# A change to a kernel

A Trainium2 kernel in raw Bass. Each change is traced through the code before it is run; then its result is given, and at the end why.

## The inputs

From the reference program:

~~~python
kernel_name = 'mk_decoder_postln_d1_seqx_r8_d3d1ed'
~~~

The reference program's inputs, by name, type and shape:

~~~text
x: float32 [64, 64, 256]
ctx_2048: float32 [64, 64, 256]
L0_attn_qkv_w: float32 [768, 256]
L0_attn_qkv_b: float32 [768]
L0_attn_out_w: float32 [256, 256]
L0_attn_out_b: float32 [256]
L0_attn_alibi_slopes: float32 [16]
L0_xattn_Wh: float32 [2, 128, 128]
L0_xattn_wg_w: float32 [256, 256]
L0_xattn_wo_w: float32 [256, 256]
L0_xattn_gn_gamma: float32 [256]
L0_xattn_gn_beta: float32 [256]
L0_ffn_gate_w: float32 [64, 256]
L0_ffn_experts_w1: float32 [64, 176, 256]
L0_ffn_experts_w2: float32 [64, 256, 176]
L0_ffn_shared_gate_up: float32 [704, 256]
L0_ffn_shared_down: float32 [256, 352]
~~~

## The kernel

This version passes the check below. Parts that the changes do not touch are left out, as marked.

~~~python
from contextlib import ExitStack
import math
import numpy as np
import concourse.bass as bass
from concourse import mybir
F32 = mybir.dt.float32
BF16 = mybir.dt.bfloat16
I32 = mybir.dt.int32
U32 = mybir.dt.uint32
ACT = mybir.ActivationFunctionType
ALU = mybir.AluOpType
AX = mybir.AxisListType.X
P = 128
B, S, D = 64, 64, 256
T = B * S
NT = T // P
# ... lines 17 to 19 left out
E, I, K = 64, 176, 6
IC = I // 2
SH = 2 * I
SC = 3
SE = (0, P, SH - P)
BLOCKS = T * K // P + E
FILL = 4
BW = BLOCKS + 8
WS1, WS2 = 4, 8
ROW = D + 3 * K
NOWHERE = 1 << 20
SPARE = BLOCKS - 1
# ... lines 32 to 37 stand in the diff
PER_TILE = {"pt_ready": 2, "pt_evac": 2, "w1_copied": 4, "w2_copied": 4, "h_ready": 2, "gu_ready": 2, "uplace_done": 2, "page_steps": len(PAGE), "y_evac": 4}
IM = 128
IR = I - IM
IQ = 64
W1 = 2 * (IM + IQ)
UW = W1 + 2 * D
QUAD_CREDIT = {"ux_evac": 4, "silu_done": 5, "y_evac": 6}
CREDIT = 6
def decoder_layer(nc, a, out):
    listd = nc.dram_tensor("expert_rows", ((BLOCKS + 1) * P, ROW), F32, kind="Internal").ap()
    yd = nc.dram_tensor("expert_results", (T * K, D), F32, kind="Internal").ap()
    with ExitStack() as ctx:
        def sb(name, shape, dt=F32):
            return ctx.enter_context(nc.sbuf_tensor(name, shape, dt))
        sems = {}
        def sem(name):
            if name not in sems:
                sems[name] = ctx.enter_context(nc.semaphore(name))
            return sems[name]
        def ev(name, t):
            n = PER_TILE.get(name, 1)
            return sem(name), (t + 1 + CREDIT) * n
        def paged(step, t):
            return sem("page_steps"), (t + CREDIT) * len(PAGE) + PAGE.index(step) + 1
        def clipped(name, t):
            return ev(name, min(t, NT - 1) if isinstance(t, int) else t)
        def half(name, t, h):
            return sem(name), (t + CREDIT) * 2 + h + 1
        def credit(eng, *names):
            for name in names:
                eng.sem_inc(sem(name), QUAD_CREDIT.get(name, CREDIT) * PER_TILE.get(name, 1))
        def drain(lags, ways, since, until=None):
            deep = -(-max(l for l, _ in lags) // ways) * ways
            for s in range(NT + since, NT + (deep if until is None else until)):
# ... lines 72 to 88 stand in the diff
                    f(k, u)
            return stage
        def expert_of(group, v):
            return (group & (E - 1)) + ((group >> (4 + 2 * v)) & 3) if v else group & (E - 1)
        def quad(name, q):
            return sem(name), (q + 1 + QUAD_CREDIT[name]) * PER_TILE.get(name, 1)
        def page_evac(q, v):
            return sem("y_evac"), (q + QUAD_CREDIT["y_evac"]) * 4 + v + 1
        def rounds_of(eng, deep=4):
            spared = deep // 2 - 2
            return eng.value_load(looped_n[0:1, spared:spared + 1], min_val=T * K // P // 8 - deep // 2,
                                  max_val=BLOCKS // 8 - deep // 2)
        def quads(eng, lags, looked_up=(), table=None, per=1, top=1 << 12, deep=4, looped=None, begin=None, last=None):
            if looped is None:
                looped = rounds_of(eng, deep)
            def words_of(q):
                return [eng.value_load(table[0:1, bass.ds(q * per + v, 1)], min_val=0, max_val=top - 1) for v in range(per)]
            def run(k_of, wanted, words=None, then=None, lags=lags, is_last=lambda x: False):
                for s in range(2):
                    of_lag = {l: words[l][s] for l in words} if words else {}
                    for n, (l, f) in enumerate(lags):
# ... lines 110 to 121 left out
            for g in range(deep // 2):
                run(lambda x: (x + 2 * g) // 2, lambda x: x + 2 * g >= 0, lags=begin or lags)
            ahead = {}
            for l in sorted({l for l, f in lags if f in looked_up}):
                ahead[l] = []
                for n in range(2 * per):
                    reg = eng.alloc_register()
                    ahead[l].append(reg)
                    eng.reg_load(reg, table[0:1, (deep - l) * per + n:(deep - l) * per + n + 1])
            with eng.Fori(0, looped) as i:
                if looked_up:
                    words = {l: [[eng.snap(ahead[l][r * per + v], min_val=0, max_val=top - 1) for v in range(per)]
                                 for r in range(2)] for l in ahead}
                    def load_ahead(s):
                        for l in ahead:
                            for n in range(s * per, (s + 1) * per):
                                eng.reg_load(ahead[l][n], table[0:1, bass.ds(i * (2 * per) + (deep - l + 2) * per + n, 1)])
                    run(lambda x: i + (deep + x) // 2, lambda x: True, words, load_ahead)
                else:
                    run(lambda x: i + (deep + x) // 2, lambda x: True)
            for g in range(deep // 2):
                run(lambda x: looped + (deep + x + 2 * g) // 2, lambda x: x + 2 * g < 0,
# ... lines 144 to 149 left out
        first_consts = ("ident", "wout", "bout", "bv", "wht", "tri_f")
        kc = "(c p) n -> p c n"
        ident = const("ident", a["ident"], [P, P])
# ... lines 153 to 164 left out
        wg = const("wg", a["wg"].rearrange(kc, p=P), [P, 2, D])
# ... lines 166 to 195 left out
        xtall = part([NT, 2, P])
# ... lines 197 to 215 left out
                 for name in ("ln1", "gn", "ln2", "ln3") for u in range(2)}
        for u in range(2):
            ln["ln3", 2 + u] = ln["gn", u]
            shift["ln3", 2 + u] = shift["gn", u]
        xb = [sb(f"xb{u}", [P, D]) for u in range(2)]
        cbt = [sb(f"cbt{u}", [P, 2, P]) for u in range(2)]
        mxt = [sb(f"mxt{u}", [P, RH, P]) for u in range(2)]
        adiag = sb("adiag", [P, RH, S])
        araw = sb("araw", [P, RH, S])
        afloor = sb("afloor", [P, RH, S])
# ... lines 226 to 232 stand in the diff
        lg = [sb(f"lg{u}", [P, E + 2]) for u in range(2)]
        rest = [sb(f"rest{u}", [P, E + 2]) for u in range(2)]
        chosen = [sb(f"chosen{u}", [P, E], BF16) for u in range(2)]
        topm = [sb(f"topm{u}", [P, 8]) for u in range(2)]
        top = [sb(f"top{u}", [P, 8]) for u in range(2)]
        topi = [sb(f"topi{u}", [P, 8], U32) for u in range(2)]
        ntop = [sb(f"ntop{u}", [P, 1]) for u in range(2)]
        above = sb("above", [P, NT, K])
        wsum, winv = (sb(n, [P, NT]) for n in ("wsum", "winv"))
        pair_ve, pair_rt, pair_nm, pair_rs, pair_sh = ([sb(f"pair_{n}{u}", [P, 2]) for u in range(2)]
                                                       for n in ("ve", "rt", "nm", "rs", "sh"))
        fill, after, offset, need, jump, base, place, current = (
            sb(n, [P, E]) for n in ("fill", "after", "offset", "need", "jump", "base", "place", "current"))
# ... lines 246 to 294 left out
        y6_flat = xtall[:].rearrange("p t c n -> p (t c n)")[:, 0:4 * K * D].rearrange("p (b n) -> p b n", b=4)
        y6 = [y6_flat[:, b, :].rearrange("p (k n) -> p k n", k=K) for b in range(4)]
        psum = ctx.enter_context(nc.psum_tensor("psum", [P, 8, 512], F32))
        def bank(i, n=2):
# ... lines 299 to 302 left out
        ps_pt = bank(5, 4)
# ... lines 304 to 308 left out
        ps_z, ps_w = bank(0), psum[:, 0, D:2 * D].rearrange("p (c n) -> p c n", c=2)
# ... lines 310 to 324 left out
        def slot(buf, t):
            names = "bcd"[:len(buf.shape) - 2]
            spaced = " ".join(names)
            return buf[:, bass.ds(t, 1)].rearrange(f"p a {spaced} -> p (a {names[0]}) {' '.join(names[1:])}")
        def load(eng, dst, src, name):
            eng.dma_start(dst, src).then_inc(sem(name), 16)
# ... lines 331 to 334 left out
        def prime(eng, *names):
            for name in names:
                n = primed[0]
                primed[0] += 1
                eng.dma_start(junk[0:1, n:n + 1], a["ident"][0:1, n:n + 1]).then_inc(sem(name), 16)
        def rows_landed(k, u):
            return sem(f"scatter{u}"), 16 * K * (k + 1)
        def at(stage, t, ways=2):
            stage(t // ways, t % ways)
        def two(stage):
            return lambda k, u: stage(2 * k + u // 2, u % 2)
        primed = [0]
        late_consts = [(t_[:], src) for name, (t_, src) in consts.items()
                       if name not in qkv_consts + bias_consts + first_consts]
        late_consts += [(sdn[:, 0:2, :], a["sdn_t"][0:2 * P, :].rearrange("(c p) n -> p c n", p=P)),
                        (sdn[3 * P - SH:, 2, :], a["sdn_t"][2 * P:, :])]
        n_qkv, n_bias, n_first, n_late = (16 * len(x) for x in (qkv_consts, bias_consts, first_consts, late_consts))
        def load_consts(eng, name, wanted):
            for c in wanted:
                eng.dma_start(consts[c][0][:], consts[c][1]).then_inc(sem(name), 16)
        def settle(eng):
            eng.sem_inc(sem("waits_passed"), 1)
        @block.sync
        def _(sp):
            load_consts(sp, "qkv_consts", qkv_consts[0:1])
            for t in range(2):
                load(sp, xt[t][:], a["x_t"][:, t * P:(t + 1) * P].rearrange("(c p) n -> p c n", p=P), f"xt_ld{t}")
            load_consts(sp, "first_consts", first_consts)
            sp.wait_ge(sem("zeroed"), 4)
            def load_a(k, u):
                t = 2 * k + u
                sp.wait_ge(*ev("xnb_done", t - 2))
                load(sp, xn[u][:], a["x"][rows(2 * k + u), :], f"xn_ld{u}")
            def fill(k, u):
                for i in range(2):
                    sp.dma_start(listd[bass.ds((2 * (2 * k + u) + i) * FILL * P, FILL * P), :]
                                 .rearrange("(h p) n -> p h n", p=P), zeros[:]).then_inc(sem("filled"), 16)
                if isinstance(k, int) and 2 <= 2 * k + u < 6:
                    for dst, src in late_consts[2 * k + u - 2::4]:
                        sp.dma_start(dst, src).then_inc(sem("late_consts"), 16)
            def load_b(k, u):
                t = 2 * k + u
                sp.wait_ge(*ev("a_added", t - 2))
                load(sp, cbt[u][:], a["ctx_t"][:, bass.ds(t * P, P)].rearrange("(c p) n -> p c n", p=P), f"cbt_ld{u}")
            tiles(sp, [(6, load_b), (0, load_a), (0, fill)])
            def load_c(k, u):
                t = 4 * k + u
                sp.wait_ge(*ev("zw_ready", t - 4))
                load(sp, cn[u], a["ctx"][rows(t), :], f"cn_ld{u}")
# ... lines 384 to 390 stand in the diff
            def load_down(e, i):
                sp.dma_start(ring2[:, i, :], a["w_experts"][bass.ds(e, 1), :, W1:UW].rearrange("a p n -> (a p) n"))\
                  .then_inc(sem("w2_ld"), 16)
            def when_free(e, slots, loaded, copied):
                done = sp.value_load(first[0:1, bass.ds(e - slots + 1, 1)], min_val=0, max_val=BLOCKS)
                sp.wait_ge(sem(loaded), 16 * e)
                settle(sp)
                sp.wait_ge(sem(copied), done + 4 * CREDIT)
                settle(sp)
            for e in range(WS2):
                if e:
                    sp.wait_ge(sem("w2_ld"), 16 * e)
                    if e < WS1:
                        sp.wait_ge(sem("w1_ld"), 16 * e)
# ... lines 405 to 407 left out
            sp.wait_ge(sem("tables"), 1)
            word = sp.value_load(order[0:1, 1:2], min_val=0, max_val=(1 << 16) - 1)
            for u in range(4):
                sp.wait_ge(*rows_landed(NT // 4 - 1, u))
            settle(sp)
            for v in range(2, 4):
                page = word >> 8 if v % 2 else word & 255
                sp.dma_start(ur[:, v, :], listd[bass.ds(page * P, P), :]).then_inc(sem("ur_ld0"), 16)
# ... lines 416 to 418 left out
            with sp.Fori(0, (E - WS2) // WS2) as k:
# ... lines 420 to 427 left out
            units = sp.value_load(units_n[0:1, 0:1], min_val=T * K // P // 8, max_val=BLOCKS // 8)
            for u in range(2):
                sp.wait_ge(sem(f"y_out{u}"), units * 64 + 16)
                settle(sp)
            def load_e(k, u):
                t = 4 * k + u
                sp.wait_ge(*ev("es_ready", t - 4))
                load(sp, y6[u].rearrange("p k n -> p (k n)"),
                     yd.rearrange("(t k) n -> t (k n)", k=K)[rows(t), :], f"y6_ld{u}")
            tiles(sp, [(0, load_e)], ways=4)
# ... lines 438 to 444 stand in the diff
            def keep_clock(into, moving, n=1):
                for i in range(n):
                    pe.matmul(into, ident[:], moving, start=True, stop=True)
            def project_v(k, u):
                t = 2 * k + u
                pe.wait_ge(*ev("v_evac", t - 1))
                pe.wait_ge(*ev("ot_evac", t - 3))
                if isinstance(t, int) and t == 1:
                    pe.wait_ge(sem("first_consts"), n_first)
                    for h in range(RH):
# ... lines 455 to 463 left out
            def project_qk(k, u):
                t = 2 * k + u
                pe.wait_ge(*ld("xt_ld", k, u))
                pe.wait_ge(*ev("q_evac", t - 1))
# ... lines 468 to 474 left out
            def prob_transpose(h):
                def stage(k, u):
# ... lines 477 to 480 left out
                    for g in range(4):
                        g2 = 4 * h + g
                        q = pe.transpose(ps_pt[:, g, :], prob[u][:, 2 * g2:2 * g2 + 2, :]
                                         .rearrange("p a s -> p (a s)"), ident[:])
# ... lines 485 to 494 left out
            def scores(k, u):
                t = 2 * k + u
                pe.wait_ge(*ev("q_evac", t))
# ... lines 498 to 500 left out
                if not isinstance(t, int) or t > 6:
# ... lines 502 to 510 left out
            def out_transpose(k, u):
# ... lines 512 to 514 left out
                for c in range(2):
                    q = pe.transpose(ps_ot[:, c, :], on[u][:, c * P:(c + 1) * P], ident[:])
# ... lines 517 to 528 left out
            def b_transpose(k, u):
# ... lines 530 to 533 left out
                for c in range(2):
                    q = pe.transpose(ps_bt[:, c, :], xb[u][:, c * P:(c + 1) * P], ident[:])
                q.then_inc(sem("xbt_ready"), 1)
            def b_mix(k, u):
# ... lines 538 to 540 left out
                if isinstance(t, int) and t == 0:
                    pe.wait_ge(sem("m2_done"), 1)
                for h in range(RH):
                    q = pe.matmul(ps_bm[:, h, :], m2[:, h, :], slot(xtall, t)[:, h, :], start=True, stop=True)
                q.then_inc(sem("mxt_ready"), 1)
            def b_scores(k, u):
                t = 2 * k + u
                pe.wait_ge(*ev("mxt_evac", t))
                pe.wait_ge(*ld("cbt_ld", k, u))
                pe.wait_ge(*clipped("s_read", t + 6))
                pe.wait_ge(*ev("a_kept", t - 1))
                for h in range(RH):
                    for b in range(2):
                        own = slice(b * S, (b + 1) * S)
                        q = pe.matmul(ps_a[own, h, :], cbt[u][:, h, own], mxt[u][:, h, own], start=True, stop=True)
# ... lines 556 to 561 stand in the diff
            at(b_mix, NT - 7)
            at(scores, NT - 1)
            at(prob_transpose(0), NT - 2)
            at(out_transpose, NT - 3)
            at(prob_transpose(1), NT - 2)
            pe.wait_ge(*ev("s_read", NT - 1))
            at(out_project, NT - 4)
            at(attend, NT - 2)
            at(b_scores, NT - 7)
            at(b_transpose, NT - 5)
            at(b_mix, NT - 6)
            at(prob_transpose(0), NT - 1)
            at(out_transpose, NT - 2)
            at(out_project, NT - 3)
            at(prob_transpose(1), NT - 1)
            at(out_project, NT - 2)
            at(attend, NT - 1)
            at(b_scores, NT - 6)
# ... lines 580 to 621 stand in the diff
                pe.wait_ge(*ev("z_evac", t))
                pe.wait_ge(*ev("gn_done", t - 1))
                for h in range(RH):
                    q = pe.matmul(ps_co[:, h * P:(h + 1) * P], zt[u][:, h, :], wh[:, h, :], start=True, stop=True)
                q.then_inc(sem("co_ready"), 1)
            def c_transpose(k, u):
                t = 2 * k + u
                pe.wait_ge(*ev("gn_done", t))
                pe.wait_ge(*ev("yt_done", t - 1))
                for c in range(2):
                    q = pe.transpose(ps_ct[:, c, :], ln["gn", u][5][:, c * P:(c + 1) * P], ident[:])
                q.then_inc(sem("ct_ready"), 1)
            def c_project(k, u):
                t = 2 * k + u
                pe.wait_ge(*ev("gt_done", t))
                pe.wait_ge(*ev("xsh_done", t - 4))
                for c in range(2):
                    q = pe.matmul(ps_cr, gt[u][:, c, :], wo[:, c, :], start=c == 0, stop=c == 1)
                q.then_inc(sem("cr_ready"), 1)
            def x2_transpose(k, u):
# ... lines 642 to 644 left out
                for c in range(2):
                    q = pe.transpose(ps_x2t[:, c, :], row[u][:, c * P:(c + 1) * P], ident[:])
# ... lines 647 to 660 left out
            def shared_up(g):
                ps = (ps_g, ps_u)[g]
                def stage(k, u):
                    t = 2 * k + u
                    if g == 0:
                        pe.wait_ge(*ev("x2t_evac", t))
                        pe.wait_ge(*ev("sg_done", t - 1))
                    else:
                        pe.wait_ge(*ev("sh_done", t - 1))
                    for m in range(SC):
                        for c in range(2):
                            col = g * SH + SE[m]
                            q = pe.matmul(ps[:, m, :], sgu[:, c, col:col + P], x2t[u][:, c, :],
                                          start=c == 0, stop=c == 1)
                    q.then_inc(sem("gu_ready"), 1)
                return stage
            def shared_down(k, u):
                t = 2 * k + u
                pe.wait_ge(*ev("sh_done", t))
                pe.wait_ge(*ev("xsh_done", t - 1))
                pe.wait_ge(*clipped("ln2_sum", t + 3))
# ... lines 682 to 690 stand in the diff
            at(c_out, 1)
            at(c_z_gate, 2, 4)
            at(c_project, 0)
            at(c_transpose, 1)
            at(c_out, 2)
            at(c_z_gate, 3, 4)
            at(c_project, 1)
            at(x2_transpose, 0, 4)
            at(c_transpose, 2)
            at(router, 0)
            at(c_out, 3)
            at(c_z_gate, 4, 4)
            at(ranks, 0)
            at(c_project, 2)
            at(x2_transpose, 1, 4)
            at(c_transpose, 3)
            at(router, 1)
            at(c_out, 4)
            at(shared_up(0), 0)
# ... lines 710 to 716 stand in the diff
            pe.matmul(ps_start, tri_f[0:E, 0:E], pages_of, start=True, stop=True)
            pe.matmul(ps_cum, pages_of, tri_f[0:E, 0:E + 1], start=True, stop=True).then_inc(sem("cum_ready"), 1)
            shared_up(0)((NT - 1) // 2, (NT - 1) % 2)
            pe.wait_ge(sem("own_b_done"), 1)
            for h in range(2):
                pe.matmul(ps_exp[h * E:(h + 1) * E, :], ones_f[0:E, :], before_b, start=True, stop=True)
            pe.matmul(ps_first, starts, own_b, start=True, stop=True).then_inc(sem("first_ready"), 1)
            shared_up(1)((NT - 1) // 2, (NT - 1) % 2)
            pe.wait_ge(sem("page_list_done"), 2)
            pe.matmul(ps_page, page_list, own_b, start=True, stop=True).then_inc(sem("page_ready"), 1)
# ... lines 727 to 731 left out
            keep_clock(ps_hm[:, 0:D], bout[:], 4)
            shared_down((NT - 1) // 2, (NT - 1) % 2)
            keep_clock(ps_hm[:, 0:D], bout[:], 6)
# ... lines 735 to 759 left out
            def b_up(k, u):
# ... lines 761 to 764 left out
                if isinstance(k, int) and q == 0:
# ... lines 766 to 779 left out
            def b_x_t(k, u):
# ... lines 781 to 783 left out
                for v in range(4):
                    for c in range(2):
                        m = pe.transpose(ps_ux[:, v // 2, (2 * (v % 2) + c) * P:(2 * (v % 2) + c + 1) * P],
                                         ur[:, 4 * u + v, c * P:(c + 1) * P], ident[:])
                m.then_inc(sem("ux_ready"), 1)
            quads(pe, [(1, b_x_t), (4, b_down), (2, b_up)], looped=page_rounds, last={b_down: b_down_last})
            def sum_results(k, u):
# ... lines 791 to 793 left out
                for j in range(K):
                    m = pe.matmul(ps_sum[u], ident[:], y6[u][:, j, :], start=j == 0, stop=j == K - 1)
                m.then_inc(sem("es_ready"), 1)
            tiles(pe, [(0, sum_results)], ways=4)
        @block.scalar
        def _(act):
# ... lines 800 to 802 left out
            credit(act, "v_evac", "ln1_done", "gn_done", "ln2_done", "ln3_done", "q_evac", "exp_done", "pt_evac", "ot_evac", "xbt_evac", "z_evac", "w_evac", "yt_done",
                   "x2t_evac", "lg_evac", "ntop_done", "above_done", "tope_done", "th_done",
# ... lines 805 to 809 left out
            def load_xt(k, u):
                t = 2 * k + u
                if not isinstance(t, int) or t >= 2:
# ... lines 813 to 819 left out
            def apply1(k, u):
                act.wait_ge(*ev("xb_kept", 2 * k + u - 2))
                act.wait_ge(*ev("xbt_ready", 2 * k + u - 2))
                norm_apply("ln1", 2 * k + u, u, ln["ln1", u][0][:], xb[u][:])
            def q_evac(k, u):
# ... lines 825 to 829 left out
                q.then_inc(sem("q_evac"), 1)
# ... lines 831 to 834 left out
            def pt_evac(h):
                def stage(k, u):
# ... lines 837 to 840 left out
                    act.activation(pt[u][:, 4 * h:4 * h + 4, :], ps_pt, ACT.Copy).then_inc(sem("pt_evac"), 1)
                return stage
            def v_evac(k, u):
# ... lines 844 to 846 left out
                if isinstance(t, int) and t == 1:
# ... lines 848 to 853 left out
                                       ps_v[own].rearrange("p b (g d) -> p b g d", d=HD), ACT.Copy)
                q.then_inc(sem("v_evac"), 1)
            def ot_evac(k, u):
                t = 2 * k + u
                act.wait_ge(*ev("ot_ready", t))
                act.wait_ge(*ev("r_ready", t - 2))
                for c in range(2):
                    q = act.activation(ot[u][:, c, :], ps_ot[:, c, :], ACT.Identity, bias=bv[:, c:c + 1])
                q.then_inc(sem("ot_evac"), 1)
            def xbt_evac(k, u):
# ... lines 864 to 869 stand in the diff
            at(q_evac, NT - 1)
            at(xbt_evac, NT - 6)
            at(v_evac, NT - 1)
            at(pt_evac(0), NT - 2)
            at(pt_evac(1), NT - 2)
            at(apply1, NT - 5)
            at(ot_evac, NT - 3)
            at(exps, NT - 1)
            at(xbt_evac, NT - 5)
            at(pt_evac(0), NT - 1)
            at(ot_evac, NT - 2)
            at(pt_evac(1), NT - 1)
            at(apply1, NT - 4)
            at(apply1, NT - 3)
# ... lines 884 to 892 stand in the diff
                t = 2 * k + u
# ... lines 894 to 904 stand in the diff
                act.wait_ge(*ev("pair_rstd", t - 2))
                act.activation(pair_rt[u][:], pair_ve[u][:], ACT.Sqrt).then_inc(sem("pair_root"), 1)
            def pair_root(k, u):
                pair_sqrt(2 * k + u, u)
            def group_apply(k, u):
                t = 2 * k + u
                act.wait_ge(*ev("ct_ready", t - 2))
                act.wait_ge(*ev("pair_done", t))
                act.activation(ln["gn", u][5][:], ps_co, ACT.Identity, bias=pair_sh[u][:, 0:1],
                               scale=pair_rs[u][:, 0:1]).then_inc(sem("gn_done"), 1)
            def apply2(k, u):
                t = 4 * k + u
                if isinstance(t, int) and t >= NT - 2:
                    pair_sqrt(t + 2, u % 2)
                if not isinstance(k, int) or k > 0:
                    act.wait_ge(*rows_landed(k - 1, u))
                act.wait_ge(*ev("xsh_done", t - 4))
                act.activation(row[u][:, D + K:D + 2 * K], slot(places, t), ACT.Copy)
# ... lines 923 to 926 left out
            def scale_shift(k, u):
                t = 2 * k + u
                act.wait_ge(*ev("ct_ready", t))
                act.wait_ge(*ev("gt_done", t - 2))
                for c in range(2):
                    q = act.activation(yt[u][:, c, :], ps_ct[:, c, :], ACT.Identity, bias=beta[:, c:c + 1],
# ... lines 933 to 939 left out
            def lg_evac(k, u):
# ... lines 941 to 943 left out
                act.activation(lg[u][:, 0:E], ps_lg, ACT.Copy).then_inc(sem("lg_evac"), 1)
# ... lines 945 to 949 left out
            def above_top(k, u):
                t = 4 * k + u
                act.wait_ge(*ev("ntop_done", t))
                act.activation(slot(above, t), top[u % 2][:, 0:K], ACT.Exp, bias=ntop[u % 2][:])
                act.activation(row[u][:, D + 2 * K:ROW], top[u % 2][:, 0:K], ACT.Exp, bias=ntop[u % 2][:])\
                   .then_inc(sem("above_done"), 1)
            def top6_float(k, u):
                t = 4 * k + u
                act.wait_ge(*ev("topi_done", t))
                act.activation(row[u][:, D:D + K], topi[u % 2][:, 0:K], ACT.Copy).then_inc(sem("tope_done"), 1)
            def th_g(k, u):
                t = 2 * k + u
                act.wait_ge(*half("gu_ready", t, 0))
                act.wait_ge(*ev("sg_done", t - 2))
                act.activation(th[u], ps_g, ACT.Tanh, scale=0.5).then_inc(sem("th_done"), 1)
            def exp_table(k, u):
                act.preload_act_table(ACT.Exp)
# ... lines 967 to 990 stand in the diff
            at(top6_negative, 0)
            at(above_top, 0, 4)
            at(top6_float, 0, 4)
            sqrt_table(0, 0)
            at(pair_root, 3)
            at(apply2, 1, 4)
# ... lines 997 to 1011 stand in the diff
            act.wait_ge(sem("tables"), 1)
            def load_rows(k, u, *pages_of_two):
                q = 2 * k + u
                if isinstance(k, int) and q == 0:
                    for v in range(4):
                        act.wait_ge(*rows_landed(NT // 4 - 1, v))
                act.wait_ge(*ev("ux_ready", q - 2))
                act.wait_ge(*ev("uplace_done", q - 2))
                settle(act)
                for v in range(2 if isinstance(k, int) and q == 0 else 4):
# ... lines 1022 to 1057 left out
            tiles(act, [(0, root3), (1, apply3), (1, store_e)], ways=4)
# ... lines 1059 to 1061 left out
        def _(pool):
# ... lines 1063 to 1066 left out
            for h in range(2):
                pool.dma_start(junk[0:1, 12 + h:13 + h], a["ident"][0:1, h:h + 1]).then_inc(sem(f"y_out{h}"), 16)
# ... lines 1069 to 1071 left out
            def rstd(name, col, ways=2):
                def stage(k, u):
                    t = ways * k + u
# ... lines 1075 to 1078 left out
                    pool.wait_ge(*ev(name + "_done", t - ways))
                    pool.tensor_tensor(rs[:], ve[:], mhalf[:], ALU.pow)
                    nm, sh_ = shift[name, u]
                    pool.tensor_tensor(nm[:], mv[:, 0:1], minus[:], ALU.mult).then_inc(sem(name + "_pow"), 1)
                    pool.wait_ge(*ev(name + "_pow", t))
                    pool.tensor_tensor(sh_[:], nm[:], rs[:], ALU.mult).then_inc(sem(name + "_rstd"), 1)
# ... lines 1085 to 1090 left out
            tiles(pool, [(0, add_bias), (2, rstd("ln1", 0))])
# ... lines 1092 to 1113 left out
            pool.drain()
        @block.vector
        def _(dve):
# ... lines 1117 to 1127 left out
            credit(dve, "uweight_done", "k_evac", "s_read", "max_done", "centred", "rinv_done", "o_norm", "ln1_sum",
                   "ln1_stat", "ln1_mv", "mxt_evac", "gn_stat", "gn_mv", "gt_done",
# ... lines 1130 to 1134 left out
            for h in range(H):
                q = dve.scalar_tensor_tensor(bias[:, h, :], rel[:], slopes[:, h:h + 1], causal[:], ALU.mult, ALU.add)
# ... lines 1137 to 1140 left out
            def norm_stats(name, t, u, src, ways=2):
                norm_sums(name, t, u, src)
                norm_mean(name, t, u, ways)
            def norm_sums(name, t, u, src):
                dve.bn_stats(ln[name, u][1][:], src).then_inc(sem(name + "_stat"), 1)
            def norm_mean(name, t, u, ways=2):
                _, st, mv, _, _, _ = ln[name, u]
                dve.wait_ge(*ev(name + "_stat", t))
                dve.wait_ge(*ev(name + "_done", t - ways))
# ... lines 1150 to 1156 left out
            def o_norm(k, u):
# ... lines 1158 to 1160 left out
                dve.tensor_tensor(on[u][:].rearrange("p (h d) -> p h d", h=H),
                                  ps_o.rearrange("p (h d) -> p h d", d=VD)[:, :, 0:HD],
                                  rinv[u][:].unsqueeze(2).to_broadcast([P, H, HD]), ALU.mult)\
                   .then_inc(sem("o_norm"), 1)
            def k_evac(k, u):
# ... lines 1166 to 1168 left out
                for m in range(2):
                    q = dve.scalar_tensor_tensor(kt[u][:, m, :, :], ps_k[m].unsqueeze(1).to_broadcast([P, 2, P]),
                                                 bqk[:, 2 + m:3 + m], kpar[:].unsqueeze(2).to_broadcast([P, 2, P]),
                                                 ALU.add, ALU.mult)
# ... lines 1173 to 1197 left out
            def keep_x1(k, u):
                t = 2 * k + u
                dve.wait_ge(*ev("ln1_done", t))
                dve.tensor_copy(slot(xall, t), xb[u][:]).then_inc(sem("xb_kept"), 1)
            def mxt_evac(k, u):
                t = 2 * k + u
                dve.wait_ge(*ev("mxt_ready", t))
                dve.wait_ge(*ev("a_added", t - 2))
                dve.tensor_copy(mxt[u][:], ps_bm).then_inc(sem("mxt_evac"), 1)
            def keep_a(k, u):
                t = 2 * k + u
                dve.wait_ge(*ev("a_added", t))
                dve.wait_ge(*ev("a_kept", t - 1))
                if isinstance(t, int) and t == 0:
# ... lines 1212 to 1214 left out
            tiles(dve, [(1, softmax), (0, k_evac), (4, residual1), (2, o_inverse), (7, keep_a), (4, sums1), (2, o_norm), (6, mxt_evac),
                        (4, mean1), (6, keep_x1)], until=0)
# ... lines 1217 to 1252 left out
            dve.wait_ge(sem("late_consts"), n_late)
            dve.wait_ge(sem("ad_ready"), 1)
            dve.tensor_tensor(araw[:], ps_ad, decay[:], ALU.mult).then_inc(sem("araw_done"), 1)
# ... lines 1256 to 1258 left out
            for b in range(2):
                half_ = slice(b * S, (b + 1) * S)
                dve.scalar_tensor_tensor(abd[half_, :, half_], araw[half_, :, :], -1.0, afloor[half_, :, :],
                                         ALU.mult, ALU.max)\
                   .then_inc(sem("abd_done"), 1)
            dve.wait_ge(sem("first_consts"), n_first)
            dve.scalar_tensor_tensor(tri[:], ident[:], float(CHOSEN), tri_f[:], ALU.mult, ALU.add).then_inc(sem("zeroed"), 1)
# ... lines 1266 to 1274 left out
            dve.tensor_scalar(current[:], iota_e[:, 0:E], float(P), None, ALU.mult).then_inc(sem("pages_begun"), 1)
            dve.wait_ge(sem("pages_begun"), 1)
            dve.wait_ge(sem("zeroed"), 5)
            def pair_in(name, col, ahead):
                def stage(k, u):
                    t = 4 * k + u
                    own = (u + ahead) % 2
                    mv = ln[name, u % 2][2]
                    dve.wait_ge(*ev(name + "_mv", t))
                    dve.wait_ge(*ev("pair_root", t + ahead - 2))
                    dve.tensor_scalar(pair_ve[own][:, col:col + 1], mv[:, 1:2], (GN_EPS, LN_EPS)[col], None, ALU.add)\
                       .then_inc(sem(name + "_ve"), 1)
                    dve.wait_ge(*ev("pair_done", t + ahead - 2))
                    dve.tensor_scalar(pair_nm[own][:, col:col + 1], mv[:, 0:1], -1.0, None, ALU.mult)\
# ... lines 1289 to 1297 left out
            def pair_product(t, u):
# ... lines 1299 to 1301 left out
                dve.tensor_tensor(pair_sh[u][:], pair_nm[u][:], pair_rs[u][:], ALU.mult).then_inc(sem("pair_done"), 1)
            def pair_shift(k, u):
                pair_product(4 * k + u, u % 2)
            def group_sums(k, u):
                t = 2 * k + u
                dve.wait_ge(*ev("co_ready", t))
                norm_sums("gn", t, u, ps_co)
            def group_mean(k, u):
                norm_mean("gn", 2 * k + u, u)
            def gated(k, u):
                t = 2 * k + u
# ... lines 1313 to 1319 stand in the diff
                dve.wait_ge(*ev("cr_ready", t))
                dve.wait_ge(*ev("ln2_done", t - 2))
                dve.tensor_tensor(r[:], ps_cr, slot(xall, t), ALU.add).then_inc(sem("ln2_sum"), 1)
            def sums2(k, u):
                t = 2 * k + u
                dve.wait_ge(*ev("ln2_sum", t))
                norm_sums("ln2", t, u, ln["ln2", u][0][:])
            def mean2(k, u):
                norm_mean("ln2", 2 * k + u, u)
            def top6(k, u):
                t = 2 * k + u
                dve.wait_ge(*ev("lg_evac", t))
# ... lines 1332 to 1359 left out
            def page_need(k, u):
                dve.wait_ge(*ev("rank_read", 2 * k + u))
                dve.tensor_scalar(need[:], after[:], float(P), float(P), ALU.is_gt, ALU.mult).then_inc(sem("page_steps"), 1)
            def page_start(k, u):
                t = 2 * k + u
                dve.wait_ge(*paged("need", t))
                dve.tensor_tensor_scan(pages[u][:], ones_f[:], need[:], pages[1 - u][:, E - 1:E], ALU.mult, ALU.add)                   .then_inc(sem("page_steps"), 1)
            def page_filled(k, u):
                dve.tensor_tensor(fill[:], after[:], need[:], ALU.subtract).then_inc(sem("page_steps"), 1)
            def page_beyond(k, u):
                if isinstance(k, int) and NT - 3 <= 2 * k + u <= NT - 2:
# ... lines 1371 to 1373 left out
                dve.scalar_tensor_tensor(jump[:], offset[:], float(CHOSEN + P), pages[u][:], ALU.is_ge, ALU.mult)                   .then_inc(sem("page_steps"), 1)
            def page_taken(k, u):
                t = 2 * k + u
                dve.scalar_tensor_tensor(taken_now[:], after[:], float(P), pages[u][:], ALU.is_gt, ALU.mult)\
# ... lines 1378 to 1389 left out
            def page_kept(k, u):
                t = 2 * k + u
                dve.wait_ge(*paged("taken", t))
                dve.scalar_tensor_tensor(kept_pages[:], taken_now[:], ident[:, bass.ds(t, 1)], kept_pages[:], ALU.mult, ALU.add)\
# ... lines 1394 to 1398 left out
            def destinations(k, u):
                t = 4 * k + u
                dve.wait_ge(*paged("top", t))
                if not isinstance(k, int) or k > 0:
                    dve.wait_ge(*rows_landed(k - 1, u))
                dve.tensor_scalar(dest[u][:], top_place[:, 0:K], float(-CHOSEN - P), None, ALU.add).then_inc(sem("dest_done"), 1)
            def shared_gate(k, u):
# ... lines 1406 to 1408 left out
                dve.scalar_tensor_tensor(sg[u], th[u], 1.0, ps_g, ALU.add, ALU.mult).then_inc(sem("sg_done"), 1)
            def shared_mul(k, u):
# ... lines 1411 to 1414 left out
                dve.scalar_tensor_tensor(sh[u], sg[u], 0.5, ps_u, ALU.mult, ALU.mult).then_inc(sem("sh_done"), 1)
            def add_shared(k, u):
# ... lines 1417 to 1419 left out
                dve.tensor_tensor(slot(xall, t), ps_sd, row[u][:, 0:D], ALU.add).then_inc(sem("xsh_done"), 1)
# ... lines 1421 to 1481 left out
            tiles(dve, [(1, pair_rstd), (6, add_shared), (1, pair_shift), (5, two(shared_gate)), (4, two(page_offsets)),
                        (4, two(page_need)), (4, two(page_start)), (5, two(shared_mul)), (4, two(page_filled)),
                        (4, two(page_beyond)), (4, two(page_taken)), (2, two(residual2)), (4, two(page_base)),
                        (2, two(sums2)), (4, two(page_place)), (2, two(mean2)), (0, two(group_sums)),
                        (2, pair_in("ln2", 1, 2)), (0, two(group_mean)), (4, two(page_moved)), (4, two(page_kept)),
                        (4, two(page_top)), (0, pair_in("gn", 0, 0)), (3, two(top6)), (4, destinations),
                        (3, two(top6_only)), (3, two(top6_index)), (3, two(top6_out)), (1, two(gated)),
                        (3, two(top6_mask))], 4, until=4, since=5)
# ... lines 1490 to 1517 left out
            dve.tensor_scalar(page_list[:, 0:1], iota_p[0:E, 0:1], float(P), float(-SPARE * P), ALU.mult, ALU.add)\
# ... lines 1519 to 1528 left out
            dve.scalar_tensor_tensor(found, within, iota_p[0:ORD, 0:1], ps_page, ALU.is_equal, ALU.mult)\
# ... lines 1530 to 1533 left out
            done(dve.tensor_scalar(order_f[:], ps_order[0:1, :], 1.0 / P, float(SPARE), ALU.mult, ALU.add))
            by_two = order_f[:].rearrange("p (g f) -> p f g", f=2)
            done(dve.scalar_tensor_tensor(order[:], by_two[:, 1, :], 256.0, by_two[:, 0, :], ALU.mult, ALU.add))
# ... lines 1537 to 1542 left out
            for f in (3, 2, 1):
                done(dve.tensor_tensor(steps_f[:], of_group[:, f, :], of_group[:, 0, :], ALU.subtract))
                done(dve.scalar_tensor_tensor(packed_f[:], packed_f[:], 4.0, steps_f[:], ALU.mult, ALU.add))
            done(dve.scalar_tensor_tensor(packed_f[:], packed_f[:], float(E), of_group[:, 0, :], ALU.mult, ALU.add))
            done(dve.tensor_copy(packed[:], packed_f[:]))
            def ux_evac(k, u):
# ... lines 1549 to 1555 left out
                if isinstance(k, int) and q == 0:
# ... lines 1557 to 1564 left out
            def place_mul(k, u):
# ... lines 1566 to 1568 left out
                dve.tensor_tensor(uplace[:], umatch[:].unsqueeze(2).to_broadcast([P, 4, 2, K]),
                                  ur[:, 4 * u:4 * u + 4, D + K:ROW].rearrange("p v (a k) -> p v a k", a=2), ALU.mult)\
# ... lines 1571 to 1580 left out
            def copy_up_later(k, u, group):
                if not (u == 0 and isinstance(k, int) and k == 0):
# ... lines 1583 to 1612 left out
            def add_weighted(k, u):
# ... lines 1614 to 1617 left out
                dve.scalar_tensor_tensor(r[:], ps_sum[u], winv[:, bass.ds(t, 1)], slot(xall, t), ALU.mult, ALU.add)\
# ... lines 1619 to 1624 left out
            def inverse3(k, u):
# ... lines 1626 to 1631 left out
                dve.scalar_tensor_tensor(shift["ln3", u][1][:], mv[:, 0:1], -1.0, rs[:], ALU.mult, ALU.mult)\
                   .then_inc(sem("ln3_rstd"), 1)
            tiles(dve, [(1, inverse3), (0, add_weighted), (0, sums3), (0, mean3)], ways=4)
def _shape_constants():
# ... lines 1636 to 1644 left out
    return {
        "ident": np.eye(P),
# ... lines 1647 to 1657 left out
def kernel(x, ctx_2048, L0_attn_qkv_w, L0_attn_qkv_b, L0_attn_out_w, L0_attn_out_b, L0_attn_alibi_slopes,
# ... lines 1659 to 1668 left out
    arrays = {
# ... lines 1670 to 1676 left out
        "wg": np.asarray(L0_xattn_wg_w), "wo": np.asarray(L0_xattn_wo_w),
# ... lines 1678 to 1699 left out
~~~

## The check

Each version is built for the chip and then run in the instruction-level simulator with its race detector on. The run must end, and the outputs must be finite and agree with the reference within bounds. A version can fail by a data race, a semaphore race, a deadlock, NaN or inf, wrong values, a read of memory that it has not written, or a refusal by the build. The simulator fills memory that was never written with NaN and refuses most reads of bytes that still belong to an earlier tile. The race detector takes semaphore waits and drains, with what follows from them, as order. Queue order serves between TensorE's matmuls and transposes, except in the row-tile case below; on another engine it does not order a compute instruction's write after an earlier compute instruction's read, whatever the distance. It also counts as data races, when nothing orders them, two engines on one PSUM bank and 32-partition quadrant, reads included; two matmuls from different row tiles of one tiling mode into one bank and quadrant; and two Pool instructions in which different Q7 cores both read or both write the same 16 partitions, the cores being counted from each operand's start partition. A wait on an engine's compute instruction covers its earlier compute instructions. Most reads of SBUF or PSUM bytes last written under another tensor's name are refused, padding included.

## Change 1, to the kernel above

~~~diff
--- before.py
+++ after.py
@@ -32,6 +32,7 @@
 HUGE = 3e38
 CHOSEN = 1 << 16
 ORD = NT + 1
+LEAD = 6
 ORDER = [8 * m + 2 * g + par for g in range(4) for m in range(2) for par in range(2)]
 LN_EPS, GN_EPS = 1e-5, 1e-3
 PAGE = ("need", "start", "filled", "beyond", "taken", "base", "place", "moved", "kept", "top")
@@ -72,17 +73,17 @@
                 for l, f in lags:
                     if 0 <= s - l < NT:
                         f((s - l) // ways, (s - l) % ways)
-        def tiles(eng, lags, ways=2, until=None, ahead=0, since=0):
+        def tiles(eng, lags, ways=2, until=None, ahead=0, since=0, early=0):
             deep = max(ahead, -(-max(l for l, _ in lags) // ways) * ways)
             for s in range(since, deep):
                 for l, f in lags:
                     if s - l >= 0:
                         f((s - l) // ways, (s - l) % ways)
-            with eng.Fori(0, (NT - deep) // ways) as i:
+            with eng.Fori(0, (NT - deep - early) // ways) as i:
                 for r in range(ways):
                     for l, f in lags:
                         f(i + (deep + r - l) // ways, (r - l) % ways)
-            drain(lags, ways, 0, until)
+            drain(lags, ways, -early, until)
         def but_last(f):
             def stage(k, u):
                 if not (isinstance(k, int) and 2 * k + u == NT - 1):
@@ -226,7 +227,6 @@
         abd = sb("abd", [P, RH, P])
         cn = [kt[u][:, m, :, :].rearrange("p a n -> p (a n)") for u in range(2) for m in range(2)]
         zt = [sb(f"zt{u}", [P, RH, P]) for u in range(2)]
-        wt = [sb(f"wt{u}", [P, 2, P]) for u in range(2)]
         yt = [sb(f"yt{u}", [P, 2, P]) for u in range(2)]
         gt = [sb(f"gt{u}", [P, 2, P]) for u in range(2)]
         x2t = [sb(f"x2t{u}", [P, 2, P]) for u in range(2)]
@@ -384,7 +384,7 @@
             sp.wait_ge(*ev("s_ready", NT - 1))
             tiles(sp, [(0, load_c)], ways=4)
             prime(sp, "out_st0", "out_st1", "out_st2", "out_st3")
-            sp.wait_ge(*ev("zw_ready", NT - 1))
+            sp.wait_ge(*ev("gt_done", NT - 1))
             def load_up(e, i):
                 sp.dma_start(ring1[:, i, :], a["w_experts"][bass.ds(e, 1), :, 0:W1].rearrange("a p n -> (a p) n"))\
                   .then_inc(sem("w1_ld"), 16)
@@ -438,7 +438,7 @@
         @block.tensor
         def _(pe):
             credit(pe, "qk_ready", "v_ready", "s_ready", "pt_ready", "o_ready", "ot_ready", "r_ready",
-                   "xbt_ready", "mxt_ready", "a_added", "zw_ready", "co_ready", "ct_ready",
+                   "xbt_ready", "mxt_ready", "a_added", "zw_ready", "w_ready", "co_ready", "ct_ready",
                    "cr_ready", "x2t_ready", "lg_ready", "gu_ready", "rank_ready", "sd_ready",
                    "ux_ready", "h_ready", "y_ready", "es_ready")
             pe.wait_ge(sem("qkv_consts"), n_qkv)
@@ -556,6 +556,17 @@
                 q.then_inc(sem("a_added"), 1)
             tiles(pe, [(1, project_v), (8, b_scores), (6, b_transpose), (7, b_mix), (2, prob_transpose(0)), (4, out_project),
                        (1, scores), (2, prob_transpose(1)), (3, out_transpose), (0, project_qk), (2, attend)], until=0)
+            def c_gate(k, u):
+                t = 4 * k + u
+                if isinstance(t, int) and t == 0:
+                    pe.wait_ge(*ev("q_evac", NT - 1))
+                    pe.wait_ge(sem("late_consts"), n_late)
+                pe.wait_ge(*ev("w_evac", t - 1))
+                for m in range(2):
+                    for c in range(2):
+                        q = pe.matmul(ps_w[:, m, :], wg[:, c, m * P:(m + 1) * P], slot(xtall, t)[:, c, :],
+                                      start=c == 0, stop=c == 1)
+                q.then_inc(sem("w_ready"), 1)
             at(project_v, NT - 1)
             at(b_scores, NT - 8)
             at(b_transpose, NT - 6)
@@ -580,42 +591,39 @@
             at(b_transpose, NT - 4)
             at(b_mix, NT - 5)
             at(out_transpose, NT - 1)
+            at(c_gate, 0, 4)
             at(b_scores, NT - 5)
             at(out_project, NT - 1)
             at(b_transpose, NT - 3)
             at(b_mix, NT - 4)
             at(b_transpose, NT - 2)
+            at(c_gate, 1, 4)
             at(b_scores, NT - 4)
             at(b_mix, NT - 3)
-            keep_clock(ps_pt[:, 0, :], ident[:], 2)
+            at(c_gate, 2, 4)
             at(b_scores, NT - 3)
             at(b_mix, NT - 2)
             at(b_transpose, NT - 1)
             at(b_scores, NT - 2)
             at(b_mix, NT - 1)
-            keep_clock(ps_pt[:, 0, :], ident[:], 2)
+            at(c_gate, 3, 4)
             at(b_scores, NT - 1)
-            keep_clock(ps_pt[:, 0, :], ident[:], 2)
+            at(c_gate, 4, 4)
             pe.wait_ge(*ev("ln1_sum", NT - 1))
             pe.wait_ge(sem("late_consts"), n_late)
             pe.wait_ge(*ev("a_kept", NT - 1))
             for h in range(RH):
                 q = pe.matmul(ps_ad[:, h, :], pair[:], adiag[:, h, :], start=True, stop=True)
             q.then_inc(sem("ad_ready"), 1)
-            def c_gate(k, u):
-                t = 4 * k + u
-                pe.wait_ge(*ev("w_evac", t - 1))
-                for m in range(2):
-                    for c in range(2):
-                        pe.matmul(ps_w[:, m, :], wg[:, c, m * P:(m + 1) * P], slot(xtall, t)[:, c, :],
-                                  start=c == 0, stop=c == 1)
             def c_z(k, u):
                 pe.wait_ge(*ld("cn_ld", k, u))
                 for h in range(RH):
                     q = pe.matmul(ps_z[:, h, :], cn[u][:, h * P:(h + 1) * P], abd[:, h, :], start=True, stop=True)
                 q.then_inc(sem("zw_ready"), 1)
             def c_z_gate(k, u):
-                c_gate(k, u)
+                t = 4 * k + u
+                if not isinstance(t, int) or t + LEAD < NT:
+                    c_gate(k + (u + LEAD) // 4, (u + LEAD) % 4)
                 c_z(k, u)
             def c_out(k, u):
                 t = 2 * k + u
@@ -682,9 +690,9 @@
                 for m in range(SC):
                     q = pe.matmul(ps_sd, sh[u][:, m, :], sdn[:, m, :], start=m == 0, stop=m == SC - 1)
                 q.then_inc(sem("sd_ready"), 1)
-            at(c_gate, 0, 4)
+            at(c_gate, LEAD - 1, 4)
             pe.wait_ge(sem("abd_done"), 2)
-            at(c_z, 0, 4)
+            at(c_z_gate, 0, 4)
             at(c_out, 0)
             at(c_z_gate, 1, 4)
             at(c_transpose, 0)
@@ -710,7 +718,7 @@
             at(shared_up(1), 0)
             tiles(pe, [(0, c_z_gate), (4, two(ranks)), (2, two(c_project)), (3, x2_transpose), (0, two(c_out)),
                        (1, two(c_transpose)), (3, two(router)), (4, two(but_last(shared_up(0)))), (5, two(shared_down)),
-                       (4, two(but_last(shared_up(1))))], 4, until=4, since=5)
+                       (4, two(but_last(shared_up(1))))], 4, until=4, since=5, early=8)
             pe.wait_ge(*paged("kept", NT - 1))
             pe.matmul(ps_taken, kept_pages[:], ident[:, 0:NT], start=True, stop=True).then_inc(sem("taken_ready"), 1)
             pe.wait_ge(sem("pages_done"), 1)
@@ -864,6 +872,15 @@
                 t = 2 * k + u
                 act.wait_ge(*ev("xbt_ready", t))
                 act.activation(slot(xtall, t), ps_bt, ACT.Copy).then_inc(sem("xbt_evac"), 1)
+            def w_evac(k, u):
+                t = 4 * k + u
+                act.wait_ge(*ev("w_ready", t))
+                act.wait_ge(*ev("zw_ready", t - LEAD))
+                act.activation(slot(xtall, t), ps_w, ACT.Relu).then_inc(sem("w_evac"), 1)
+            def w_evac_ahead(k, u):
+                t = 4 * k + u
+                if not isinstance(t, int) or t + LEAD < NT:
+                    w_evac(k + (u + LEAD) // 4, (u + LEAD) % 4)
             tiles(act, [(3, exps), (2, v_evac), (2, q_evac), (7, xbt_evac), (3, pt_evac(0)), (0, load_xt), (6, apply1),
                         (3, pt_evac(1)), (4, ot_evac)], until=1)
             at(exps, NT - 2)
@@ -884,9 +901,12 @@
             at(xbt_evac, NT - 4)
             at(ot_evac, NT - 1)
             at(apply1, NT - 2)
+            at(w_evac, 0, 4)
             at(xbt_evac, NT - 3)
             at(xbt_evac, NT - 2)
+            at(w_evac, 1, 4)
             at(apply1, NT - 1)
+            at(w_evac, 2, 4)
             at(xbt_evac, NT - 1)
             act.wait_ge(sem("late_consts"), n_late)
             def z_evac(k, u):
@@ -894,11 +914,6 @@
                 act.wait_ge(*ev("zw_ready", t))
                 act.wait_ge(*ev("co_ready", t - 2))
                 act.activation(zt[u][:], ps_z, ACT.Copy).then_inc(sem("z_evac"), 1)
-            def w_evac(k, u):
-                t = 2 * k + u
-                act.wait_ge(*ev("zw_ready", t))
-                act.wait_ge(*ev("gt_done", t - 2))
-                act.activation(wt[u][:], ps_w, ACT.Relu).then_inc(sem("w_evac"), 1)
             def pair_sqrt(t, u):
                 act.wait_ge(*clipped("gn_ve", t))
                 act.wait_ge(*ev("ln2_ve", t - 2))
@@ -967,24 +982,27 @@
             def sqrt_table(k, u):
                 act.preload_act_table(ACT.Sqrt)
             act.preload_act_table(ACT.Sqrt)
+            at(w_evac, 3, 4)
+            at(w_evac, 4, 4)
+            at(w_evac, 5, 4)
             at(z_evac, 0)
-            at(w_evac, 0)
+            at(w_evac_ahead, 0, 4)
             at(pair_root, 0)
             at(z_evac, 1)
             at(group_apply, 0)
-            at(w_evac, 1)
+            at(w_evac_ahead, 1, 4)
             at(scale_shift, 0)
             at(pair_root, 1)
             at(z_evac, 2)
             at(group_apply, 1)
-            at(w_evac, 2)
+            at(w_evac_ahead, 2, 4)
             at(scale_shift, 1)
             at(pair_root, 2)
             at(apply2, 0, 4)
             at(group_apply, 2)
             at(x2t_evac, 0)
             at(z_evac, 3)
-            at(w_evac, 3)
+            at(w_evac_ahead, 3, 4)
             at(lg_evac, 0)
             exp_table(0, 0)
             at(scale_shift, 2)
@@ -997,15 +1015,15 @@
             at(group_apply, 3)
             at(x2t_evac, 1)
             at(z_evac, 4)
-            at(w_evac, 4)
+            at(w_evac_ahead, 4, 4)
             at(lg_evac, 1)
             at(scale_shift, 3)
             exp_table(0, 0)
             at(th_g, 0)
             sqrt_table(0, 0)
             tiles(act, [(1, two(pair_root)), (3, apply2), (0, two(z_evac)), (1, two(group_apply)), (4, two(top6_negative)), (3, two(x2t_evac)),
-                        (4, top6_float), (0, two(w_evac)), (1, two(scale_shift)), (3, two(lg_evac)),
-                        (4, exp_table), (4, above_top), (4, two(th_g)), (4, sqrt_table)], ways=4, ahead=8, since=5)
+                        (4, top6_float), (0, w_evac_ahead), (1, two(scale_shift)), (3, two(lg_evac)),
+                        (4, exp_table), (4, above_top), (4, two(th_g)), (4, sqrt_table)], ways=4, ahead=8, since=5, early=8)
             act.preload_act_table(ACT.Silu)
             act.wait_ge(sem("counted"), 1)
             page_rounds = rounds_of(act, 6)
@@ -1313,7 +1331,7 @@
                 dve.wait_ge(*ev("yt_done", t))
                 dve.wait_ge(*ev("w_evac", t))
                 dve.wait_ge(*ev("cr_ready", t - 2))
-                dve.tensor_tensor(gt[u][:], yt[u][:], wt[u][:], ALU.mult).then_inc(sem("gt_done"), 1)
+                dve.tensor_tensor(gt[u][:], yt[u][:], slot(xtall, t), ALU.mult).then_inc(sem("gt_done"), 1)
             def residual2(k, u):
                 t = 2 * k + u
                 r = ln["ln2", u][0]
~~~

### Trace

1. The diff, in order.
- `LEAD = 6` is added; `tiles` gains `early`, which shortens the Fori and starts the drain earlier.
- The buffers `wt0/wt1` go away.
- SP: the wait before the `ring1` loads moves from `zw_ready` to `gt_done`, both at NT-1.
- PE: `w_ready` is credited. `c_gate` moves up, gains waits and increments `w_ready`. `c_gate` 0 to 4 go into the phase-B tail, replacing three `keep_clock` calls. `c_z_gate(t)` now issues `c_gate(t+6)` and then `c_z(t)`. `early=8` is set.
- ACT: `w_evac` writes `slot(xtall, t)`. `w_evac` 0 to 5 are issued by hand, then `w_evac_ahead`. `early=8` is set.
- DVE: `gated` reads `slot(xtall, t)`.
- PSUM touched: `ps_w`, which is `psum[:, 0, D:2 * D]`, beside `ps_z = bank(0)`.

2. Loop arithmetic. T = 4096, so NT = 32. On PE the largest lag is 5, so deep = 8, and the Fori runs (32-8-8)/4 = 4 trips. Lag 0 covers s = 8 to 23, and the drain starts at s = 24. On ACT `ahead=8` gives the same ranges. In the Fori, `c_gate` reaches at most t = 29. In the drain, `t + LEAD < NT` admits t = 24 and 25, giving gates 30 and 31. Gate 31 is k = 6+(1+6)//4 = 7, u = 3. By hand, gates 0 to 4 and 5 precede `c_z_gate(0)`, which issues gate 6. Every gate 0 to 31 is issued once, in order, and ACT's list matches: 0 to 5, then 6 to 31. The counts close.

3. Credits. `w_ready` starts at 6, and `w_evac(0)` waits for 7, which gate 0 supplies. `c_gate(0)` waits `w_evac` at -1+1+6 = 6, the credit. `w_evac(5)` waits `zw_ready` for t = -1, value 6, also the credit. `w_evac(6)` waits for 7, which `c_z(0)` gives. These close.

4. Can the tails deadlock? PE: gate 0, `b_transpose(NT-3)`, `b_transpose(NT-2)`, gate 1, gate 2, `b_transpose(NT-1)`, gate 3, gate 4. ACT: `w_evac(0)`, `xbt_evac(NT-3)`, `xbt_evac(NT-2)`, `w_evac(1)`, `apply1(NT-1)`, `w_evac(2)`, `xbt_evac(NT-1)`, `late_consts`, then `w_evac` 3, 4, 5. `apply1(NT-1)` needs `xbt_ready(NT-3)`, already issued on PE. Gate 3 needs `w_evac(2)`, which needs gate 2. Gate 5 stands before PE's `abd_done` wait, so `w_evac(5)` does not depend on it. `late_consts` are sent in SP's first fill steps. No cycle appears.

5. Overwriting `xtall`. `w_evac(t)` writes slot t while `b_mix(t)` and `c_gate(t)` read it. The matmuls of `c_gate(t)` are followed by `w_ready`, and `b_mix(t)` precedes them on PE: even `b_mix(NT-1)` precedes gate 4. A wait on PE's instruction covers its earlier ones, so the write is ordered. `gated` waits `ev("w_evac", t)` before its read. Shapes are [P, 2, P] on both sides, and both DVE inputs are SBUF tensors starting at partition 0. `y6` reuses `xtall` only after the expert phase. This closes.

6. SP's new wait. Does `gt_done(31)` still cover `zw_ready(31)`? `gated(31)` waits `yt_done(31)`, made by a scale_shift that waits `ct_ready`, whose transpose waits `gn_done`, made after `co_ready`-dependent statistics. `c_out` waits `z_evac`, which waits `zw_ready`. It covers it, and the `xtall` read by `gated` as well.

7. Bank 0 entering the new scheme. `c_gate(0)` waits `q_evac(NT-1)` before writing bank 0. The other bank assignments of phase B are in lines left out, so nothing further is claimed there.

8. Bank 0 in steady state. `ps_w` and `ps_z` share bank 0 and all four quadrants; the Trainium skill's PSUM page says two engines on the same bank and quadrant collide even at disjoint columns. For t up to 25: `c_gate(t+6)` waits `w_evac(t+5)`. On ACT, `z_evac(t-1)` precedes `w_evac_ahead(t-1)`, which is `w_evac(t+5)`, so both reads are finished before PE writes. Then `c_z(t)` follows on PE, and `w_evac(t+6)` waits `ev("zw_ready", t)`, so that read starts after both writes. Trip t = 10: gate 16 waits `w_evac(15)`, `c_z(10)` follows, then `z_evac(10)` and `w_evac(16)` read. Closed.

9. What happens when the gates run out? At s = 25, PE issues gate 31 and `c_z(25)`. ACT then reads `ps_w` in `w_evac(31)`, after `zw_ready(25)`. At s = 26, `26 + LEAD < NT` is false, so `c_z_gate(26)` is only `c_z`: `pe.wait_ge(*ld("cn_ld", k, u))` and a matmul into `ps_z`. The wait on `w_evac` that came with `c_gate` is gone for this trip. SP's load for tile 26 waits only `zw_ready(22)`.

10. Does another PE wait between them cover `w_evac(31)`? ACT's order at s = 25 is pair_root(25-1), apply2(22), `z_evac(25)`, `group_apply(24)`, top6_negative(21), `x2t_evac(22)`, `top6_float(21)`, `w_evac(31)`, scale_shift(24), and on.
- `c_out(25)` waits `z_evac(25)`, which is earlier than `w_evac(31)` on ACT.
- `c_transpose(24)` waits `gn_done(24)` and `yt_done(23)`, both earlier.
- `c_project(23)` waits `gt_done(23)` and `xsh_done(19)`, from earlier work.
- `shared_up(0)` for 21 waits `x2t_evac(21)` and `sg_done(20)`; `shared_up(1)` waits `sh_done(20)`.
- `shared_down(20)` waits `sh_done(20)`, `xsh_done(19)` and `ln2_sum(23)`. DVE's `residual2(23)` stands before its `gated(24)`, and even that waits only `w_evac(24)`.
- The waits of router(22) and ranks(21) are left out. An evacuation of `ps_lg` they might need would be that of tile 21, issued on ACT at s = 24.

No printed wait reaches `w_evac(31)`.

11. Is the reverse order available? `w_evac(31)` waits `w_ready(31)` and `zw_ready(25)`, not `zw_ready(26)`. So ACT's read of bank 0 and PE's write of `c_z(26)` are ordered neither way.

12. Later trips: `c_z(27)` follows `c_out(26)`, which waits `z_evac(26)`, after `w_evac(31)` on ACT. Only the pair at 26 is open, and the bytes are disjoint, so it is a bank conflict and not an overwrite.

13. Weighing. Counts, credits, the `xtall` reuse and deadlock checks close. The one open place is `c_z(26)` on PE against `w_evac(31)` on ACT in bank 0, where dropping the gate also drops the wait. The detector goes by order from waits, so timing does not hide it. The residual doubt is the unprinted waits of router and ranks. The forecast is a data race by PSUM bank conflict.

Verdict before the run: it fails with a data race (chance of passing: 13 in 100).

### Result

The version failed with a data race.

~~~text
PsumBankConflict: PSUM bank conflict (core 0): PE WRITE(psum) and the earlier Activation READ(psum) both use PSUM bank 0, partitions 0-31, and nothing orders them: the earlier instruction is Activation instruction #743 and engine PE is only synchronized with Activation instructions through #741.
Prior Instruction I-4707 : ACT Activation wait:S[zw_ready]>=32 out=[dt.float32@arena_set+7936:[[19008, 128], [1, 256]]] in=[dt.float32@psum_set+256:[[4096, 128], [1, 256]], 0, 1, 0] func=ActivationFunctionType.Relu  update:S[w_evac]++1
Current Instruction I-2799 :  PE Matmult wait:S[cn_ld2]>=112 out=[dt.float32@psum_set:[[4096, 128], [1, 128]]] in=[dt.float32@abd_set:[[256, 128], [1, 128]], dt.float32@arena_set+9216:[[19008, 128], [1, 128]]] start_tensor_calc=True stop_tensor_calc=True tile_size=(128, 128) tile_position=(0, 0) 
~~~

## Trying a fix

Steps 9 to 11 found this. `zw_ready` >= 32 is 25 + 1 + 6, so ACT #743 is `w_evac(31)`; `cn_ld2` >= 112 is 16 * 7, load 7 of slot 2, so the PE matmul is `c_z(26)`. The repair must supply the `w_evac(31)` wait that left with the gate.

~~~diff
--- before.py
+++ after.py
@@ -625,4 +625,6 @@
                 if not isinstance(t, int) or t + LEAD < NT:
                     c_gate(k + (u + LEAD) // 4, (u + LEAD) % 4)
+                elif t + LEAD == NT:
+                    pe.wait_ge(*ev("w_evac", NT - 1))
                 c_z(k, u)
             def c_out(k, u):
~~~

Before `c_z(26)`, PE now waits for `w_evac` at 38, so ACT's last read of `ps_w` is ordered, and queue order carries this to later trips. `w_evac(31)` needs `w_ready(31)`, `zw_ready(25)` and earlier work, none from trip 26, so no deadlock is expected; steady trips wait in the same shape. Counts do not change. What remains is a fault hidden so far, in left-out bank or arena uses. Chance of passing: 86 in 100.

The patched version passed the check.

The run confirms that the wait on `w_evac(31)` closes the race and that the check finds no further fault; the patched version was not run on a chip. The patch cures the fault and keeps the change whole. It gives up only the freedom of `c_z(26)` on PE to run before or beside the last `ps_w` read on ACT, which is in the same bank. The printed code shows no second place to mend.

## Why change 1 failed

The rule is the check's: two engines on one PSUM bank and 32-partition quadrant must be ordered, reads included. In the first passing kernel each `c_z_gate(t)` ran `c_gate(t)`, whose wait on `w_evac(t - 1)` preceded `c_z(t)`. The Trainium skill's PSUM page says such an overlap raises `PSUM_COLLISION` and corrupts reads even at disjoint columns, so a chip is exposed when the two overlap (not run).

The trace in hindsight. The forecast was right, and by the reported cause.

One clause of step 10 is false: `gated(24)` does not wait only `w_evac(24)`. It also waits `yt_done(24)`, made by `scale_shift(24)`, which stands after `w_evac(31)` on ACT, so a PE wait on `gated(24)` would have covered the read. The step's conclusion stands, because `residual2(23)`, whose `ln2_sum` PE waits for, comes before `gated(24)` on DVE.

Step 10 rested partly on left-out lines: it named the waits of router and ranks, and those of `x2_transpose` are left out too. The failing run settles that doubt, since it found PE not synchronized with the read.

Step 7 left the phase-B bank assignments open; the patched version passing the check settles that for the simulator only. Step 12's claim that the pair at 26 is the only open one fits the patched version, which passes with one added wait.

To carry over. When a stage is run ahead and skipped for the last tiles, list the waits that disappear with it, and check the trips from the first skipped one on against any other engine still using the same PSUM bank and quadrant.
